# A change to a kernel

A Trainium2 kernel in Tile. Each change is traced through the code before it is run; then its result is given, and at the end why.

## The inputs

From the reference program:

~~~python
kernel_name = 'mk_adj_preln_d4_adj_64_d51e58'
~~~

The reference program's inputs, by name, type and shape:

~~~text
x: float32 [16, 1024, 64]
adj: float32 [16, 1024, 1024]
nodemask: bool [16, 1024]
L0_gnn_kernel: float32 [64, 64]
L1_gnn_W: float32 [64, 256]
L1_gnn_b: float32 [64]
L2_gnn_W1: float32 [64, 128]
L2_gnn_b1: float32 [128]
L2_gnn_W2: float32 [128, 64]
L2_gnn_b2: float32 [64]
L3_gnn_weight: float32 [64, 64]
L3_gnn_bias: float32 [64]
~~~

## The kernel

This version passes the check below. Parts that the changes do not touch are left out, as marked.

~~~python
import heapq
from contextlib import ExitStack
import numpy as np
import concourse.bass as bass
import concourse.tile as tile
from concourse import mybir
from concourse.bass import ds
from concourse.masks import make_identity
F32 = mybir.dt.float32
F16 = mybir.dt.float16
BF16 = mybir.dt.bfloat16
F8 = mybir.dt.float8e4
# ... lines 13 to 19 left out
P = 128
N = 1024
T = N // P
HT = T // 2
F = 64
H = 128
K = 16
TG = 2
E = 8
# ... lines 29 to 38 left out
ROW_BUFS = 5
PASSES = 3
PERIOD = 474.0
LATER = dict(
    graph=-2909.0, rank=-1697.0, lists=-2440.0, table=-1118.0, layer1=688.0, sort=610.0, out=2073.0
# ... lines 44 to 51 left out
def packed():
    parts = [(r, s, k) for s in range(T) for k, r in enumerate(rows_of(s)) if r < P]
    out = []
    for r, s, k in sorted(parts, reverse=True):
        for g in out:
            at = sum(x[3] for x in g)
            if at + r <= P:
                g.append((s, k, at, r))
                break
        else:
            out.append([(s, k, 0, r)])
# ... lines 63 to 80 left out
def _sizes(side, known):
    axes, inside = [], None
    for word in side.replace("(", " ( ").replace(")", " ) ").split():
        if word == "(":
            inside = []
        elif word == ")":
            axes.append(inside)
            inside = None
        elif inside is None:
            axes.append([word])
        else:
            inside.append(word)
    return axes
def rearranged(shape, pattern, known):
    left, right = (_sizes(x, known) for x in pattern.split("->"))
    known = dict(known)
    for n, names in zip(shape, left):
# ... lines 98 to 101 left out
class Noted:
    def __init__(self, base, shape, make, dtype=None):
        self.base, self.shape, self.make = base, tuple(shape), make
        self.dtype = dtype or base.dtype
    def view(self, shape, f, dtype=None):
        return Noted(self.base, shape, lambda: f(self.make()), dtype or self.dtype)
    def bitcast(self, dtype):
        size = mybir.dt.size
        n = self.shape[-1] * size(self.dtype) // size(dtype)
        return self.view((*self.shape[:-1], n), lambda t: t.bitcast(dtype), dtype)
    def __getitem__(self, key):
        shape = np.broadcast_to(np.int8(0), self.shape)[key].shape
        return self.view(shape, lambda t: t[key])
    def rearrange(self, pattern, **known):
        shape = rearranged(self.shape, pattern, known)
        return self.view(shape, lambda t: t.rearrange(pattern, **known))
    def unsqueeze(self, axis):
        shape = self.shape[:axis] + (1,) + self.shape[axis:]
# ... lines 120 to 124 left out
class Base:
    def __init__(self, dtype, psum=False, room=None, loose=False):
        self.dtype, self.psum, self.room, self.loose = dtype, psum, room, loose
        self.tile, self.writers, self.readers, self.users = None, [], [], []
class PlanPool:
    def __init__(self, plan, pool, bufs, psum):
        self.plan, self.pool, self.bufs, self.psum = plan, pool, bufs, psum
        self.rooms = {}
    def tile(self, shape, dtype, name, tag=None, bufs=None):
        tag = tag or name
        bufs = bufs or self.bufs
        room = self.rooms.setdefault(tag, [])
        base = Base(dtype, self.psum, (room, len(room), bufs))
        room.append(base)
        def make():
            if base.tile is None:
                base.tile = self.pool.tile(list(shape), dtype, name=name, tag=tag, bufs=bufs)
            return base.tile
        return Noted(base, shape, make)
class Step:
    __slots__ = (
        "at", "engine", "f", "args", "kw", "cost", "land", "after", "batch", "stage", "start", "end",
    )
class Plan:
# ... lines 149 to 154 left out
    def fixed(self, tile, dtype, loose=False):
        base = Base(dtype, loose=loose)
        return Noted(base, tile.shape, lambda: tile)
    def note(self, engine, op, args, kw):
        s = Step()
        s.at, s.engine, s.f, s.args, s.kw = len(self.steps), engine, op, args, kw
        outs = [kw["out"] if "out" in kw else args[0]]
        if kw.get("accum_out") is not None:
            outs.append(kw["accum_out"])
        ins = [x for x in (*args, *kw.values()) if isinstance(x, Noted)]
        ins = [x for x in ins if not any(x is o for o in outs)]
        s.cost, s.land = cost(engine, op, outs[0], ins, kw)
        s.batch, s.stage = self.batch, self.stage
        after = {}
        def wait(step, ends):
            after[step] = after.get(step, False) or ends
        for x in ins:
            for w in x.base.writers:
                wait(w, True)
        for x in outs:
            if not isinstance(x, Noted) or x.base.loose:
                continue
            b = x.base
# ... lines 178 to 188 left out
        for x in ins:
            x.base.readers.append(s)
            x.base.users.append(s)
        for x in outs:
            if isinstance(x, Noted) and not x.base.loose:
                b = x.base
                if b.readers:
                    b.writers, b.readers = [], []
                b.writers.append(s)
                b.users.append(s)
        after.pop(s, None)
        s.after = list(after.items())
        self.steps.append(s)
    def listed(self, links, want):
        left, ready = [0] * len(self.steps), [0.0] * len(self.steps)
        start, done = [0.0] * len(self.steps), []
        for after in links:
# ... lines 206 to 210 left out
        for i, n in enumerate(left):
            if not n:
                heapq.heappush(wait[engine[i]], (0.0, want[i], i))
        while len(done) < len(self.steps):
            best = None
            for e, at in enumerate(free):
# ... lines 217 to 220 left out
                if t is not None and (best is None or t < best[0]):
# ... lines 222 to 226 left out
            done.append(i)
# ... lines 228 to 233 left out
    def order(self):
        steps = self.steps
        on, back = ([[] for _ in steps] for _ in range(2))
        alone = [0.0] * len(steps)
        for s in steps:
            for a, ends in s.after:
                if ends:
                    lag = a.land + (self.CROSS if a.engine != s.engine else 0.0)
                else:
                    lag = 0.0 if a.engine == s.engine else -a.cost
                on[a.at].append((s.at, lag))
                back[s.at].append((a.at, lag))
                if a.batch == s.batch:
                    t = alone[a.at] + (a.cost + a.land if ends else 0.0)
                    alone[s.at] = max(alone[s.at], t)
        want = [alone[s.at] + s.batch * PERIOD + LATER[s.stage] for s in steps]
        best = None
        for n in range(PASSES):
            start, done = self.listed(on, want)
            length = max(t + s.cost + s.land for t, s in zip(start, steps))
            if best is None or length < best[0]:
                best = length, start, done
            late = [-(t + s.cost) for t, s in zip(start, steps)]
            late, _ = self.listed(back, late)
            want = [-(t + s.cost) for t, s in zip(late, steps)]
        self.length, start, done = best
        for t, s in zip(start, steps):
            s.start, s.end = t, t + s.cost
        return [steps[i] for i in done]
    def issue(self):
        def real(x):
            return x.make() if isinstance(x, Noted) else x
        for s in self.order():
            f = getattr(getattr(self.nc, s.engine), s.f)
            f(*[real(x) for x in s.args], **{k: real(x) for k, x in s.kw.items()})
class PlanEngine:
    def __init__(self, plan, name):
        self.plan, self.name = plan, name
    def __getattr__(self, op):
        return lambda *args, **kw: self.plan.note(self.name, op, args, kw)
def cost(engine, op, out, ins, kw):
    size = {id(x): int(np.prod(x.shape[1:])) for x in (out, *ins)}
    n = max(size.values())
    wide = [x for x in (out, *ins) if isinstance(x, Noted) and size[id(x)] > 1]
    narrow = all(x.dtype in (BF16, F16) for x in wide)
    psum = any(x.base.psum for x in wide)
# ... lines 280 to 286 stand in the diff
            return (0.08 if narrow else 0.17), 0.25
        if any(getattr(x, "dtype", None) in (BF16, F16) for x in (*wide, *kw.values())):
            return max(0.06, n * 0.28e-3), 0.25
        return max(0.1, n * 2.1e-3), 0.25
    if engine == "scalar":
        pointers = sum(isinstance(kw.get(x), Noted) for x in ("scale", "bias"))
        more = 0.15 if kw.get("accum_out") is not None else 0.0
        return 0.09 + 0.84e-3 * n + (0.0, 0.053, 0.187)[pointers] + more, 0.1
    if engine == "gpsimd":
        return 0.3, 0.1
    if op == "bn_stats":
        return 0.067 + 1.045e-3 * size[id(ins[0])], 0.1
    if op == "max_index":
        return 1.24, 0.1
    if op in ("tensor_scalar", "tensor_copy") and not psum:
        return 0.067 + (0.35e-3 if narrow else 0.53e-3) * n, 0.1
    if op == "tensor_tensor" and narrow and not psum and n < N:
        return 0.067 + 0.7e-3 * n, 0.1
    if op == "tensor_tensor_scan":
        n = 2 * n
    return 0.067 + 1.045e-3 * n, 0.1
# ... lines 308 to 315 stand in the diff
        self.tc, self.nc, self.ins, self.out = tc, tc.nc, ins, out
        self.B = ins["x"].shape[0]
    def constants(self, pool, work, psum):
        nc, ins = self.nc, self.ins
        ident = pool.tile([P, P], F32, name="ident")
        make_identity(nc, ident)
        ident_bf = pool.tile([P, P], BF16, name="ident_bf")
        nc.vector.tensor_copy(ident_bf, ident)
        off_diag = pool.tile([P, P], BF16, name="off_diag")
        nc.vector.tensor_scalar(off_diag, ident, -1.0, 1.0, ALU.mult, ALU.add)
        self.ident, self.ident_bf, self.off_diag = ident, ident_bf, off_diag
        io = work.tile([P, N], I32, name="io")
        nc.gpsimd.iota(io, pattern=[[-1, N]], base=N, channel_multiplier=0)
        self.keys = pool.tile([P, N], F16, name="keys")
        nc.vector.tensor_copy(self.keys, io)
        ik = work.tile([P, K], I32, name="ik")
        nc.gpsimd.iota(ik, pattern=[[1, K]], base=0, channel_multiplier=0)
        self.ranks = pool.tile([P, K], F32, name="ranks")
        nc.vector.tensor_copy(self.ranks, ik)
        self.eps = pool.tile([P, 1], F32, name="eps")
        nc.vector.memset(self.eps, 1e-5)
        self.ones = pool.tile([P, 1], F32, name="ones")
        nc.vector.memset(self.ones, 1.0)
        wbd = pool.tile([P, 6, P], F32, name="wbd")
        nc.vector.memset(wbd, 0.0)
        for n, w in ((0, ins["L0_gnn_kernel"]), (5, ins["L3_gnn_weight"])):
            nc.sync.dma_start(out=wbd[0:F, n, 0:F], in_=w)
            nc.scalar.dma_start(out=wbd[F:P, n, F:P], in_=w)
        wd = work.tile([F, 4, 2, F], F32, name="wd")
        for h in range(2):
            nc.sync.dma_start(
                out=wd[:, :, h, :], in_=ins["L1_gnn_W"].rearrange("o (k f) -> o k f", f=F)
            )
        for k in range(4):
            ps = psum.tile([P, F], F32, name="ps", tag="tr")
            nc.tensor.transpose(ps, wd[:, k].rearrange("o h f -> o (h f)"), ident[0:F, 0:F])
            nc.vector.tensor_copy(wbd[0:F, 1 + k, 0:F], ps[0:F])
            nc.vector.tensor_copy(wbd[F:P, 1 + k, F:P], ps[F:P])
        self.wbd = wbd
        w1 = pool.tile([P, 2, H], F32, name="w1")
# ... lines 356 to 371 left out
        for name in ("L1_gnn_b", "L2_gnn_b2", "L3_gnn_bias"):
            rest = work.tile([1, F], F32, name="bias_rest")
            nc.sync.dma_start(out=rest, in_=ins[name].rearrange("(o f) -> o f", o=1))
            t = pool.tile([3, F], BF16, name=f"parts_{name}")
            for n in range(3):
                part = work.tile([1, F], BF16, name=f"bias_part{n}")
                nc.vector.tensor_copy(part, rest)
                nc.sync.dma_start(out=t[n : n + 1, :], in_=part)
                if n < 2:
                    left = work.tile([1, F], F32, name=f"bias_left{n}")
# ... lines 382 to 384 left out
        rows = self.B * T
        m8 = work.tile([rows, P], ins["nodemask"].dtype, name="m8")
        nc.sync.dma_start(out=m8, in_=ins["nodemask"].rearrange("b (t p) -> (b t) p", p=P))
        mf = work.tile([rows, P], F32, name="mf")
        nc.vector.tensor_copy(mf, m8)
        ps = psum.tile([P, rows], F32, name="ps_m", tag="tr")
        nc.tensor.transpose(ps, mf, ident[0:rows, 0:rows])
        self.mask = pool.tile([P, rows], F32, name="mask")
        nc.vector.tensor_copy(
            self.mask.rearrange("p (b q h) -> p b q h", b=self.B, h=2),
            ps.rearrange("p (b h q) -> p b q h", b=self.B, h=2),
        )
        self.over = pool.tile([P, rows], F32, name="over")
    def counted(self, pool, work, name, shape, pattern, base=0, step=0, dtype=F32):
        n = int(np.prod(shape))
        io = work.tile([P, n], I32, name=f"{name}_i")
        view = io if len(pattern) == 1 else io.rearrange(
            "p (a b) -> p a b", b=pattern[-1][1]
        )
        self.nc.gpsimd.iota(view, pattern=pattern, base=base, channel_multiplier=step)
        out = pool.tile([P, *shape], dtype, name=name)
        flat = out if len(shape) == 1 else out.rearrange("p a b -> p (a b)")
        self.nc.vector.tensor_copy(flat, io)
        return out
    def sorted_constants(self, pool, work, psum):
        nc = self.nc
        self.unit = pool.tile([P, 1], F32, name="unit")
        nc.vector.memset(self.unit, 1.0)
        self.quarter = pool.tile([P, 1], F32, name="quarter")
        nc.vector.memset(self.quarter, 0.25)
        self.ones8 = pool.tile([P, E], F32, name="ones8")
        nc.vector.memset(self.ones8, 1.0)
        self.ones8_bf = pool.tile([P, E], BF16, name="ones8_bf")
        nc.vector.memset(self.ones8_bf, 1.0)
        self.ones_bf = pool.tile([P, P], BF16, name="ones_bf")
        nc.vector.memset(self.ones_bf, 1.0)
        self.numbers = pool.tile([P, N + E], F16, name="numbers")
        io = work.tile([P, N], I32, name="numbers_i", tag="io")
        nc.gpsimd.iota(io, pattern=[[1, N]], base=0, channel_multiplier=0)
        nc.vector.tensor_copy(self.numbers[:, 0:N], io)
        nc.vector.memset(self.numbers[:, N : N + E], 4.0 * N)
        d = self.counted(work, work, "col_row", [P], [[1, P]], step=-1)
        self.upper = pool.tile([P, P], BF16, name="upper")
        nc.vector.tensor_scalar(self.upper, d, 0.0, None, ALU.is_gt)
        self.classes = self.counted(pool, work, "classes", [C], [[1, C]])
        self.starts = self.counted(pool, work, "starts", [T + 1], [[P, T + 1]])
        kv = self.counted(work, work, "kv", [T * C], [[-1, T], [T, C]])
        w = T * C
        ps = psum.tile([w, P], F32, name="kvt", tag="tr")
        nc.tensor.transpose(ps, kv, self.ident)
        kvt = work.tile([w, 1], F32, name="kvt_sb")
# ... lines 436 to 441 stand in the diff
            nc.vector.tensor_copy(
                self.given[:, b * T : (b + 1) * T, 0], node.rearrange("p a b -> p (a b)")
            )
        nc.vector.tensor_copy(self.given[:, :, 1], self.mask)
        place = self.counted(work, work, "place_of", [T], [[P, T]], step=1)
        self.caps = pool.tile([P, T], F32, name="caps")
        nc.vector.memset(self.caps, 0.0)
        for r in ROWS:
            nc.vector.scalar_tensor_tensor(
                self.caps, place, float(r), self.caps, ALU.is_lt, ALU.add
            )
        self.closed = pool.tile([P, T + 1, E], F32, name="closed")
        nc.vector.memset(self.closed, float(N))
        for k, r in enumerate(ROWS):
            for out, at in (
                ((self.closed[:, 0, k : k + 1], place[:, 0:1]),
                 (self.closed[:, 2 : T + 1, k], place[:, 1:T]))
                if k < E
                else ((self.closed[:, 1, k - E : k - E + 1], place[:, 0:1]),)
            ):
                nc.vector.tensor_scalar(out, at, float(r), float(N), ALU.is_ge, ALU.mult)
        self.taus = pool.tile([P, 3, T], F32, name="taus")
        for n, (tau, _) in enumerate(TAUS):
            nc.vector.memset(self.taus[:, n, :], tau)
        self.big = pool.tile([P, F], F32, name="big")
        nc.vector.memset(self.big, BIG)
        self.rows = [pool.tile([P, N + E], F32, name=f"row{n}") for n in range(ROW_BUFS)]
        self.high = [pool.tile([P, N + E], F32, name=f"high{n}") for n in range(1)]
        for r in self.rows + self.high:
            nc.vector.memset(r[:, N : N + E], 1.0)
        self.tables = [
            self.p_tables.tile([N + 1, F], F32, name=f"table{n}") for n in range(3)
        ]
        for t in self.tables:
            nc.sync.dma_start(out=t[N : N + 1, :], in_=self.big[0:1, :])
    def pool(self, ctx, name, bufs, space=None):
        kw = {} if space is None else {"space": space}
        return ctx.enter_context(self.tc.tile_pool(name=name, bufs=bufs, **kw))
    def graph_pools(self, ctx, name, rows):
        self.p_row = self.pool(ctx, f"{name}_rows", rows)
        self.p_nb = self.pool(ctx, f"{name}_nb", T)
# ... lines 483 to 485 left out
    def pools(self, ctx, name, deep):
        def pool(what, bufs, space=None):
# ... lines 488 to 492 left out
        self.ps_tr = pool("ps_tr", 2, PSUM)
# ... lines 494 to 498 left out
    def feat(self, name, tag, bufs):
        if self.phase:
            tag, bufs = name, FAST_BUFS[self.phase][name]
# ... lines 502 to 530 left out
    def product(self, at, u, plus_self):
        nc = self.nc
        ps = self.ps_prod.tile([P, HT * P], F32, name="prod")
        for j in range(T):
            for h in range(2):
                rows = ps[h * F : (h + 1) * F, :]
                steps = [(rows, at[:, j, h * HT * P : (h + 1) * HT * P])]
                if plus_self and j // HT == h:
                    q = j % HT
                    steps.insert(j == 0, (rows[:, q * P : (q + 1) * P], self.ident))
                for n, (dst, rhs) in enumerate(steps):
# ... lines 542 to 549 left out
        nc.scalar.copy(out, ps)
        return out
    def times(self, ps, ft, n, start=True, stop=True, one_group=False):
# ... lines 553 to 561 left out
        ps = self.ps_node.tile([P, T, F], F32, name="node")
# ... lines 563 to 567 left out
    def feature_major(self, x):
        ps = self.ps_node.tile([P, HT * P], F32, name="featm", tag="node")
# ... lines 570 to 573 left out
        self.nc.scalar.copy(out, ps)
        return out
    def sorted_slots(self, cur, n, inner, other, p=1):
        nc = self.nc
        while p < n:
            k = p
            while k >= 1:
# ... lines 581 to 583 left out
                lo = 0 if k == p else k * inner
                mid = [
                    x[:, :, lo : width - lo].rearrange(
# ... lines 587 to 593 left out
                if lo:
                    nc.scalar.copy(b[:, :, 0:lo], a[:, :, 0:lo])
                    nc.scalar.copy(b[:, :, width - lo : width], a[:, :, width - lo : width])
# ... lines 597 to 600 left out
    def rank_weights(self, out, ranks, count, tmp):
        nc = self.nc
        for n, (tau, wt) in enumerate(TAUS):
# ... lines 604 to 610 left out
    def graph(self, b, mask):
        nc = self.nc
        at = self.p_at.tile([P, T, N], F32, name="at")
        rs = self.p_small.tile([P, T], F32, name="rs")
        nbs, rems = [], []
        for g in range(2):
            cums = []
            m = self.p_small.tile([P, HT], F32, name="m")
            for q in range(HT):
# ... lines 620 to 629 left out
                for half in range(2):
                    ps = self.ps_tr.tile([P, HT, P], F32, name="tr", tag="tr")
# ... lines 632 to 637 left out
                    else:
                        nc.scalar.copy(dst, ps)
# ... lines 640 to 646 left out
                nbs.append(nb)
                cums.append(cum)
# ... lines 649 to 663 left out
            for q in range(HT):
# ... lines 665 to 667 left out
                nc.vector.scalar_tensor_tensor(
                    rem, away, dist[:, q : q + 1], nbs[g * HT + q], ALU.is_equal, ALU.mult
                )
                rems.append(rem)
        return at, rs, nbs, rems
    def neighbours(self, nbs, rems, over, key_all=None):
        nc = self.nc
        first = self.p_small.tile([P, T, K], F32, name="first")
        for t in range(T):
# ... lines 677 to 681 left out
            base = self.p_m.tile([P, N], F16, name="base")
            nc.vector.tensor_tensor(base, nbs[t], rems[t], ALU.subtract)
            nc.vector.tensor_tensor(base, base, self.keys, ALU.mult)
            key = self.p_m.tile([P, N], F16, name="key") if key_all is None else key_all[:, slot(t), :]
            nc.vector.scalar_tensor_tensor(key, ps, -2.0 * N, base, ALU.mult, ALU.add)
# ... lines 687 to 692 left out
            if key_all is not None:
# ... lines 694 to 696 left out
        idx = self.p_small.tile([P, T, K], U32, name="idx")
        nc.vector.tensor_scalar(idx, first, -1.0, float(N), ALU.mult, ALU.add)
# ... lines 699 to 707 left out
        return idx, weights
    def quantiles(self, h, idx, weights, table):
        nc = self.nc
        agg = self.activations("agg")
        for g in range(T // TG):
# ... lines 713 to 715 left out
            av = a.rearrange("p (t k f) -> p t k f", t=TG, f=F)
            for q in range(TG):
                s = g * TG + q
                nc.scalar.copy(av[:, q, K - 1, :], h[:, s, :])
                for k in range(K - 1):
                    nc.gpsimd.indirect_dma_start(
                        out=av[:, q, k, :],
                        out_offset=None,
                        in_=table,
                        in_offset=bass.IndirectOffsetOnAxis(ap=idx[:, s, k : k + 1], axis=0),
# ... lines 726 to 729 left out
            o = b if s is a else a
# ... lines 731 to 751 left out
        for at in range(0, width, 8):
# ... lines 753 to 765 left out
    def any_node(self, pool, psum, name, over):
        nc = self.nc
        n = over.shape[1]
        ps = psum.tile([1, n], F32, name=f"{name}_any", tag="tr")
        nc.tensor.matmul(ps, lhsT=self.ones, rhs=over, start=True, stop=True)
# ... lines 771 to 773 left out
    def sort_all(self, h, key_all, over, agg):
        nc, tc = self.nc, self.tc
        with tc.tile_pool(name="all", bufs=1) as pool:
            table = self.p_dram.tile([F, N], F32, name="table_f")
            ht = self.feature_major(h)
            for half in range(2):
                nc.sync.dma_start(
                    out=table[:, half * HT * P : (half + 1) * HT * P],
# ... lines 782 to 784 left out
            nc.gpsimd.iota(io, pattern=[[1, N]], base=0, channel_multiplier=0)
            ranks = pool.tile([P, N], F32, name="ranks_n")
            nc.vector.tensor_copy(ranks, io)
            flags = self.any_node(pool, self.ps_tr, "slots", over)
            where, many = self.marked(pool, "slots", flags, T)
            many = nc.values_load(many[0:1, 0:1], min_val=0, max_val=T)
            with tc.For_i(0, many) as i:
                s = nc.values_load(where[0:1, ds(i, 1)], min_val=0, max_val=T - 1)
                near = pool.tile([P, N], F32, name="near")
                nc.vector.tensor_copy(
                    near, key_all.rearrange("p s n -> p (s n)")[:, ds(s * N, N)]
                )
                nc.vector.tensor_scalar(near, near, 0.0, None, ALU.is_gt)
                count = pool.tile([P, 1], F32, name="count_n")
                nc.vector.tensor_reduce(count, near, AX.X, ALU.add)
# ... lines 800 to 803 left out
                nc.vector.tensor_scalar(near, near, -1.0, -BIG, ALU.add, ALU.mult)
                got = pool.tile([P, F], F32, name="got")
                for c in range(0, F, CG):
                    a = pool.tile([P, CG * N], F32, name="all_a")
                    b = pool.tile([P, CG * N], F32, name="all_b")
                    rows = [x.rearrange("p (c n) -> p c n", n=N) for x in (a, b)]
                    nc.sync.dma_start(
                        out=rows[0],
                        in_=table[c : c + CG, :]
# ... lines 813 to 815 left out
                    nc.vector.tensor_tensor(
                        rows[0], rows[0], near.unsqueeze(1).to_broadcast([P, CG, N]), ALU.max
                    )
                    res = self.sorted_slots(a, N, 1, b)
                    v = rows[res is b]
# ... lines 821 to 825 left out
    def redo(self):
        nc, tc = self.nc, self.tc
        with ExitStack() as ctx:
            pool = self.pool(ctx, "redo", 1)
            self.pools(ctx, "redo", False)
            flags = self.any_node(pool, self.ps_tr, "batches", self.over)
# ... lines 832 to 847 left out
    def fast_pools(self, ctx):
        def pool(what, bufs, space=None):
            made = self.pool(ctx, f"fast_{what}", bufs, space)
            return Phased(self, PlanPool(self.plan, made, bufs, space is PSUM))
# ... lines 852 to 859 left out
        self.ps_tr = pool("ps_tr", 2, PSUM)
        self.ps = pool("ps", 1, PSUM)
# ... lines 862 to 865 left out
    def bank(self, kind, shape=(P, T, F)):
        return self.ps.tile(shape, F32, name=kind, tag="node" if self.phase == "_0" else kind)
    def fast_graph(self, b):
        nc = self.nc
        at = self.p_at.tile([P, T, N], F8, name="at")
        n1 = self.p_lists.tile([P, T], F32, name="n1")
        found = self.p_lists.tile([P, T, E], U32, name="found")
        for t in range(T):
            s = slot(t)
            full = self.rows[(b * T + t) % len(self.rows)]
# ... lines 876 to 880 left out
            ps = self.ps_tr.tile([P, T, P], BF16, name="tr")
# ... lines 882 to 885 left out
            nc.scalar.copy(at[:, :, t * P : (t + 1) * P], ps, saturate=False)
# ... lines 887 to 891 left out
    def by_degree(self, b, n1, found):
# ... lines 893 to 897 left out
        nc.vector.tensor_tensor(
# ... lines 899 to 901 left out
            ALU.is_equal,
# ... lines 903 to 905 left out
        tb_ps = self.ps_tr.tile([P, HT * P], F32, name="tb", tag="tr")[0:w, 0:P]
        nc.tensor.matmul(tb_ps, lhsT=hot_flat, rhs=self.ones_bf, start=True, stop=True)
        tb = p.tile([w, P], BF16, name="tb_sb")
        nc.scalar.copy(tb, tb_ps)
        ps = self.ps_tr.tile([P, HT * P], F32, name="ranks", tag="tr")
        flat = ps[:, 0:w]
        ps = flat.rearrange("p (s c) -> p s c", s=T)
# ... lines 913 to 929 left out
        place = p.tile([P, T], F16, name="place")
        nc.vector.scalar_tensor_tensor(place, nth, -float(P), rank, ALU.mult, ALU.add)
        there = self.p_lists.tile([P, T, P], F16, name="there", bufs=1)
        nc.vector.tensor_tensor(
            there,
            over_tiles(self.numbers[:, 0:P]),
            place.unsqueeze(2).to_broadcast([P, T, P]),
            ALU.is_equal,
# ... lines 938 to 940 left out
        nc.scalar.copy(pay[:, :, E], n1)
        nc.scalar.copy(pay[:, :, E + 1 : PAY], self.given[:, b * T : (b + 1) * T, :])
# ... lines 943 to 950 left out
        ps = self.ps_tr.tile([P, HT * P], F32, name="sorted", tag="tr")
        ps = ps[:, 0 : T * PAY].rearrange("p (s c) -> p s c", s=T)
# ... lines 953 to 960 left out
        near = self.p_lists.tile([P, T + 1, E], F32, name="near")
        nc.scalar.copy(near[:, 0, :], ps[:, 0, 0:E])
        nc.scalar.copy(near[:, 2 : T + 1, :], ps[:, 1:T, 0:E])
        meta = self.p_lists.tile([P, 3, T], F32, name="meta", bufs=3)
        nc.scalar.copy(meta, ps[:, :, E:PAY].rearrange("p s c -> p c s"))
        return near, meta
    def dilated(self, b, near, meta):
# ... lines 968 to 984 left out
        nc.vector.scalar_tensor_tensor(
            past, self.numbers, near[:, 0, E - 1 : E], high, ALU.is_gt, ALU.mult
# ... lines 987 to 989 left out
        nc.vector.tensor_scalar(near[:, 1, :], more, float(N), None, ALU.min)
        ones = p.tile([P, T + 1, E], F32, name="ones_found")
        nc.vector.tensor_scalar(ones, near, float(N), None, ALU.is_lt)
# ... lines 993 to 996 left out
        own = p.tile([P, T + 1, E], F32, name="own")
        for lo, hi, first in ((0, 2, 0), (2, T + 1, 1)):
            n = hi - lo
            who = node[:, first : first + 1] if n == 2 else node[:, first:T].unsqueeze(2)
            who = who.unsqueeze(2) if n == 2 else who
            nc.vector.tensor_tensor(
                own[:, lo:hi, :], near[:, lo:hi, :], who.to_broadcast([P, n, E]), ALU.is_equal
            )
        nc.vector.scalar_tensor_tensor(near, own, float(N), near, ALU.mult, ALU.max)
        nc.vector.tensor_tensor(near, near, self.closed, ALU.max)
        good = p.tile([P, T + 1, E], F32, name="good")
        nc.vector.tensor_scalar(good, near, float(N), None, ALU.is_lt)
        near16 = near[:, 0:2, :].rearrange("p g e -> p (g e)")
# ... lines 1010 to 1024 left out
        which = p.tile([P, 2], F32, name="which")
        junk = p.tile([P, 2 * E], F32, name="junk16")
        for n in range(2):
            nc.vector.scalar_tensor_tensor(
                rem[:, n, :], cum, skip[:, n : n + 1], good16, ALU.is_equal, ALU.mult
            )
            nc.vector.scalar_tensor_tensor(
                junk,
                near16,
                -FAR / N,
                rem[:, n, :],
                ALU.add,
                ALU.mult,
                accum_out=which[:, n : n + 1],
            )
        base = p.tile([P, 1], F32, name="base")
        nc.vector.tensor_scalar(base, node[:, 0:1], FAR + float(b * N * N), None, ALU.add)
        where = p.tile([P, 2], U32, name="where")
        nc.vector.scalar_tensor_tensor(
            where, which, float(N), base.to_broadcast([P, 2]), ALU.mult, ALU.add
        )
        both = p.tile([2 * DILATED, 1], U32, name="both")
        for n in range(2):
            nc.sync.dma_start(
                out=both[n * DILATED : (n + 1) * DILATED, :], in_=where[0:DILATED, n : n + 1]
            )
        hits = p.tile([2 * DILATED, 1], F32, name="hits")
        nc.gpsimd.memset(hits, 0.0)
        nc.gpsimd.indirect_dma_start(
            out=hits,
            out_offset=None,
            in_=self.ins["adj"].rearrange("b n (j o) -> (b n j) o", o=1),
            in_offset=by_row(both),
            bounds_check=self.B * N * N - 1,
            oob_is_err=False,
        )
        nc.vector.tensor_tensor(rem[:, 0, :], rem[:, 0, :], rem[:, 1, :], ALU.add)
        nc.vector.tensor_tensor(good16, good16, rem[:, 0, :], ALU.subtract)
        nc.vector.scalar_tensor_tensor(
            near16, rem[:, 0, :], float(N), near16, ALU.mult, ALU.max
        )
# ... lines 1066 to 1077 stand in the diff
        nc.vector.tensor_tensor(far, meta[:, 0, :], self.caps, ALU.is_gt)
        nc.vector.tensor_tensor(over, over, far, ALU.max)
        few = over[0 : 2 * DILATED, 0:1]
        nc.vector.tensor_tensor(few, few, hits, ALU.max)
        cnt = p.tile([P, T + 1], F32, name="cnt")
        nc.vector.tensor_reduce(cnt, good, AX.X, ALU.add)
        nc.vector.tensor_tensor(cnt[:, 1:2], cnt[:, 0:1], cnt[:, 1:2], ALU.add)
        pos = p.tile([P, 3, T], F32, name="pos")
        nc.vector.tensor_tensor(
            pos, self.taus, cnt[:, 1 : T + 1].unsqueeze(1).to_broadcast([P, 3, T]), ALU.mult
        )
        dist = p.tile([P, 3 * T, K], F32, name="dist")
        nc.vector.tensor_tensor(
            dist,
            self.ranks.unsqueeze(1).to_broadcast([P, 3 * T, K]),
            pos.rearrange("p n s -> p (n s)").unsqueeze(2).to_broadcast([P, 3 * T, K]),
            ALU.subtract,
        )
        nc.scalar.activation(dist, dist, AF.Abs)
        nc.scalar.activation(dist, dist, AF.Relu, bias=self.quarter, scale=-0.25)
        part = dist.rearrange("p (n s) k -> p n (s k)", n=3)
        weights = self.p_lists.tile([P, T, K], F32, name="weights")
        flat = weights.rearrange("p s k -> p (s k)")
        nc.vector.scalar_tensor_tensor(flat, part[:, 1], 2.0, part[:, 0], ALU.mult, ALU.add)
        nc.vector.tensor_tensor(flat, flat, part[:, 2], ALU.add)
        return idx, shared_idx, self_idx, weights
    def own(self, idx, s):
        return idx[:, 0:2, :].rearrange("p g e -> p (g e)") if s == 0 else idx[:, s + 1, :]
    def gather(self, out, table, index):
        self.nc.gpsimd.indirect_dma_start(
            out=out,
            out_offset=None,
            in_=table,
            in_offset=by_row(index),
            bounds_check=N,
            oob_is_err=False,
        )
    def fast_quantiles(self, table, lists):
        nc = self.nc
# ... lines 1117 to 1128 stand in the diff
            a = self.p_sort.tile([P, count * n * F], F32, name=f"a{n}", bufs=2)
            b = self.p_sort.tile([P, count * n * F], F32, name=f"b{n}", bufs=1)
            av = a.rearrange("p (g k f) -> p g k f", g=count, f=F)
            def place(s, k):
                return (k // n, k % n) if s == 0 else (s - lo + halves - alone, k)
            for s in range(lo, hi):
                rows = rows_of(s)
                cap = len(rows)
                empty = [k for k, r in enumerate(rows) if r < P]
                empty += range(cap + 1, n * (2 if halves and s == 0 else 1))
                while empty:
                    group, k = place(s, empty[0])
                    many = 1
                    while many < len(empty) and place(s, empty[many]) == (group, k + many):
                        many += 1
                    nc.scalar.copy(
                        av[:, group, k : k + many, :],
                        self.big.unsqueeze(1).to_broadcast([P, many, F]),
                    )
                    empty = empty[many:]
                own = self.own(idx, s)
                group, k = place(s, cap)
                self.gather(av[:, group, k, :], table, self_idx[:, s : s + 1])
                for k, r in enumerate(rows):
# ... lines 1153 to 1163 stand in the diff
                size = halves * n * F
                self.sorted_slots(r[:, 0:size], halves * n, F, o[:, 0:size], n)
            rv, ov = (x.rearrange("p (g k f) -> p g k f", g=count, f=F) for x in (r, o))
            if halves:
                w = weights[:, 0:1, 0 : halves * n].rearrange("p s (g k) -> p (s g) k", k=n)
                self.times_weights(ov[:, 0:halves], rv[:, 0:halves], w)
            self.times_weights(ov[:, halves:], rv[:, halves:], weights[:, lo + alone : hi, 0:n])
            k = n // 2
            while k > 1:
                nc.vector.tensor_tensor(
                    ov[:, :, 0:k, :], ov[:, :, 0:k, :], ov[:, :, k : 2 * k, :], ALU.add
                )
                k //= 2
            nc.vector.tensor_tensor(
                agg[:, lo + alone : hi, :], ov[:, halves:, 0, :], ov[:, halves:, 1, :], ALU.add
            )
            if halves:
                both = ov[:, 0:halves, 0, :]
                nc.vector.tensor_tensor(both, both, ov[:, 0:halves, 1, :], ALU.add)
                nc.vector.tensor_tensor(agg[:, 0, :], both[:, 0, :], both[:, 1, :], ALU.add)
        return agg
    def times_weights(self, out, x, w):
        self.nc.vector.tensor_tensor(
            out, x, w.unsqueeze(3).to_broadcast(list(out.shape)), ALU.mult
        )
    def parts(self, x):
        nc = self.nc
        rest = self.p_u.tile([P, T, F], F32, name="rest")
        lo = self.p_u.tile([P, T, F], BF16, name="lo")
        yield tops(x)
        nc.vector.tensor_tensor(rest, x, tops(x), ALU.subtract)
        yield tops(rest)
        nc.vector.tensor_tensor(lo, rest, tops(rest), ALU.subtract)
        yield lo
    def fast_product(self, at, u, plus_self):
        nc = self.nc
        ps = self.bank("prod", (P, HT * P))
        for n, part in enumerate(self.parts(u)):
            for j in range(T):
                for h in range(2):
                    nc.tensor.matmul(
# ... lines 1205 to 1213 left out
        nc.scalar.copy(out, ps)
# ... lines 1215 to 1224 left out
    def unsorted(self, agg, h, meta):
        nc = self.nc
        parts = list(self.parts(agg))
        ps = self.bank("prod", (P, HT * P))
        for s in range(T):
            back = self.p_f.tile([P, N], BF16, name="back")
            nc.vector.tensor_scalar(
                back, self.numbers[:, 0:N], meta[:, 1, s : s + 1], None, ALU.is_equal
            )
            for n, part in enumerate(parts):
# ... lines 1235 to 1245 left out
        nc.scalar.copy(out, ps)
        return out
    def graph_of(self, b, mask, over, key_all=None):
        at, rs, nbs, rems = self.graph(b, mask)
        return (at, rs, *self.neighbours(nbs, rems, over, key_all))
    def to_table(self, b, at, rs, product, table):
# ... lines 1252 to 1272 left out
        ps = self.ps_node.tile([P, T, F], F32, name="node")
# ... lines 1274 to 1286 left out
        ps = self.ps_node.tile([P, T, F], F32, name="node")
# ... lines 1288 to 1305 left out
        for half in range(2):
            nc.sync.dma_start(
                out=nodes(table[0:N, :].rearrange("(o n) f -> o n f", o=1), half),
# ... lines 1309 to 1313 left out
        ps = self.ps_node.tile([P, T, F], F32, name="node")
# ... lines 1315 to 1336 left out
        ps = self.ps_node.tile([P, T, F], F32, name="node")
# ... lines 1338 to 1343 left out
    def layers(self, b, mask, graph, redo):
        at, rs, idx, weights = graph
        table = self.p_dram.tile([N, F], F32, name="table")
        x2, h = self.to_table(b, at, rs, self.product, table)
        agg = self.quantiles(h, idx, weights, table)
# ... lines 1349 to 1351 left out
    def fast_normed(self, n, x, *factors):
# ... lines 1353 to 1366 left out
        base = p.tile([P, T], F32, name=f"norm_bias{n}")
        nc.vector.scalar_tensor_tensor(base, mean, -1.0, rstd, ALU.mult, ALU.mult)
        out = []
        for m, f in enumerate(factors):
            if f is None:
                out.append((rstd, base))
# ... lines 1373 to 1376 left out
            nc.vector.tensor_tensor(bs, base, f, ALU.mult)
            out.append((sc, bs))
        return out
    def by_node(self, out, x, func, scale, bias=None):
        for s in range(T):
            more = {} if bias is None else dict(bias=bias[:, s : s + 1])
# ... lines 1383 to 1393 left out
    def fast_to_table(self, b, at, rs, table):
# ... lines 1395 to 1411 left out
        norm, = self.fast_normed(0, x, d0)
        u = self.factor("u")
        self.by_node(u, x, AF.Relu, *norm)
        pt = self.fast_product(at, u, True)
        ps = self.bank("node")
        self.times(ps, pt, 0)
        y = self.p_x.tile([P, T, F], F32, name="y", bufs=1)
        self.by_node(y, ps, AF.Relu, d0)
        nc.vector.tensor_tensor(x, x, y, ALU.add)
        self.phase, self.plan.stage = "_1", "layer1"
        norm, = self.fast_normed(0, x, None)
        h = self.activations("h")
        self.by_node(h, x, AF.Relu, *norm)
        u = self.factor("u")
        nc.vector.tensor_tensor(u, h, over_features(d1), ALU.mult)
        ps = self.bank("node", (P, HT * P))
        for q in range(HT):
            pair = h[:, 2 * q : 2 * q + 2, :].rearrange("p h f -> p (h f)")
            nc.tensor.transpose(ps[:, q * P : (q + 1) * P], pair, self.ident)
        ht = self.factor("ft_sb").rearrange("p s f -> p (s f)")
        nc.scalar.copy(ht, ps)
        ps = self.bank("node")
        self.biased(ps, "L1_gnn_b")
        self.times(ps, ht, 1, start=False, one_group=True)
        nc.vector.tensor_tensor(x, x, ps, ALU.add)
        acc = self.bank("acc")
        for k in range(1, 4):
            pt = self.fast_product(at, u, True)
            self.times(acc, pt, 1 + k, start=k == 1, stop=k == 3, one_group=True)
            if k < 3:
                ps = self.bank("node")
                for q in range(HT):
                    nc.tensor.transpose(
                        ps[:, 2 * q : 2 * q + 2, :], pt[:, q * P : (q + 1) * P], self.ident
                    )
                u = self.factor("u")
                self.by_node(u, ps, AF.Copy, d11)
        y = self.p_x.tile([P, T, F], F32, name="y", bufs=1)
        self.by_node(y, acc, AF.Copy, d1)
        nc.vector.tensor_tensor(x, x, y, ALU.add)
        norm, = self.fast_normed(1, x, None)
# ... lines 1453 to 1459 stand in the diff
        return x, h
    def fast_to_output(self, b, at, x, ot):
        nc = self.nc
        ps = self.bank("node")
        self.biased(ps, "L2_gnn_b2")
        for half in range(2):
            pm = self.bank("prod", (H, HT * P))
            nc.tensor.matmul(pm, lhsT=self.w1[:, half, :], rhs=ot, start=True, stop=True)
            hid = self.factor("hid").rearrange("p s f -> p (s f)")
            nc.scalar.activation(hid, pm, AF.Relu, bias=self.b1)
            for q in range(HT):
                nc.tensor.matmul(
                    ps[:, 2 * q + half, :],
                    lhsT=hid[:, q * P : (q + 1) * P],
                    rhs=self.w2,
                    start=False,
                    stop=half == 1 and q == HT - 1,
                )
        y = self.p_x.tile([P, T, F], F32, name="y", bufs=1)
        mask = self.mask[:, b * T : (b + 1) * T]
        self.by_node(y, ps, AF.Copy, mask)
        nc.vector.tensor_tensor(x, x, y, ALU.add)
        norm, = self.fast_normed(1, x, None)
        u = self.factor("u")
        self.by_node(u, x, AF.Relu, *norm)
        pt = self.fast_product(at, u, False)
        ps = self.bank("node")
        self.biased(ps, "L3_gnn_bias")
        self.times(ps, pt, 5, start=False, one_group=True)
        nc.vector.tensor_tensor(x, x, ps, ALU.add)
        for half in range(2):
            nc.sync.dma_start(out=nodes(self.out[b : b + 1], half), in_=x[:, half::2, :])
    def fast(self):
        nc, plan = self.nc, self.plan
        self.overs = [
            plan.fixed(self.over[:, b * T : (b + 1) * T], F32) for b in range(self.B)
        ]
        self.rows = [plan.fixed(t, F32) for t in self.rows]
        self.high = [plan.fixed(t, F32) for t in self.high]
        self.tables = [plan.fixed(t, F32) for t in self.tables]
        self.nc = plan
        done = {}
        def first(b):
            plan.batch, plan.stage, self.phase = b, "graph", "_g"
            at, n1, found = self.fast_graph(b)
            plan.stage = "rank"
            near, meta = self.by_degree(b, n1, found)
            plan.stage = "lists"
            lists = self.dilated(b, near, meta)
            self.phase, plan.stage = "_0", "table"
            table = self.tables[b % len(self.tables)]
            x, h = self.fast_to_table(b, at, n1, table)
            done[b] = at, table, lists, meta, x, h
        def second(b):
            plan.batch, plan.stage, self.phase = b, "sort", "_b"
            at, table, lists, meta, x, h = done.pop(b)
            agg = self.fast_quantiles(table, lists)
# ... lines 1517 to 1524 left out
        self.phase, self.nc = "", nc
        with self.tc.manual_schedule():
            plan.issue()
    def run(self):
        tc = self.tc
        with ExitStack() as ctx:
            const = ctx.enter_context(tc.tile_pool(name="const", bufs=1))
            self.p_tables = self.pool(ctx, "tables", 1, DRAM)
            with ExitStack() as inner:
                more = self.pool(inner, "more_const", 1)
                with tc.tile_pool(name="cwork", bufs=1) as work, tc.tile_pool(
                    name="cpsum", bufs=2, space=PSUM
                ) as psum:
                    self.constants(const, work, psum)
                    self.sorted_constants(more, work, psum)
# ... lines 1540 to 1546 left out
def kernel(**inputs):
# ... lines 1548 to 1551 left out
    for name in _INS:
        a = np.ascontiguousarray(inputs[name])
        if a.dtype == np.bool_:
            a = a.view(np.uint8)
        arrays[f"in_{name}_dram"] = a
        aps[name] = nc.dram_tensor(
            f"in_{name}_dram", a.shape, mybir.dt.from_np(a.dtype), kind="ExternalInput"
# ... lines 1559 to 1564 left out
~~~

## The check

Each version is built for the chip and then run in the instruction-level simulator with its race detector on. The run must end, and the outputs must be finite and agree with the reference within bounds. A version can fail by a data race, a semaphore race, a deadlock, NaN or inf, wrong values, a read of memory that it has not written, or a refusal by the build. The simulator fills memory that was never written with NaN and refuses most reads of bytes that still belong to an earlier tile. Tile gives a tile its slot at its first write; tiles of one tag take their slots in the order in which the code first writes them, while other ready work may be reordered; a deadlock over slots is found when the kernel is built.

## Change 1, to the kernel above

~~~diff
--- before.py
+++ after.py
@@ -280,7 +280,7 @@
     if op == "indirect_dma_start":
         return 1.45, 1.5 if out.shape[-1] < N else 3.5
     if op == "dma_start":
-        return 0.1, 2.2 if n < N else 3.6
+        return 0.35 if n == N else 0.5, 2.2 if n < N else 3.6
     if engine == "tensor":
         n = size[id(out)]
         if op == "transpose":
@@ -308,8 +308,9 @@
 class Phased:
     def __init__(self, kernel, pool):
         self.kernel, self.pool = kernel, pool
-    def tile(self, shape, dtype, name, tag=None, **kw):
-        return self.pool.tile(shape, dtype, name=name, tag=(tag or name) + self.kernel.phase, **kw)
+    def tile(self, shape, dtype, name, tag=None, phase=None, **kw):
+        tag = (tag or name) + (self.kernel.phase if phase is None else phase)
+        return self.pool.tile(shape, dtype, name=name, tag=tag, **kw)
 class Kernel:
     phase = ""
     def __init__(self, tc, ins, out):
@@ -436,6 +437,9 @@
         nc.vector.tensor_copy(kvt, ps[:, 0:1])
         self.before = pool.tile([w, w], BF16, name="before")
         nc.vector.tensor_scalar(self.before, kv[0:w, :], kvt, None, ALU.is_lt)
+        d = self.counted(work, work, "col_past", [3 * P], [[1, 3 * P]], base=-P, step=-1)
+        self.shift = pool.tile([P, 3 * P], F32, name="shift")
+        nc.vector.tensor_scalar(self.shift, d, 0.0, None, ALU.is_equal)
         node = self.counted(work, work, "node_of", [HT, 2], [[P, HT], [HT * P, 2]], step=1)
         self.given = pool.tile([P, self.B * T, 2], F16, name="given")
         for b in range(self.B):
@@ -1066,12 +1070,18 @@
         idx = self.p_lists.tile([P, T + 1, E], U32, name="idx")
         nc.vector.tensor_copy(idx, near)
         shared = packed()
+        ps = self.ps_tr.tile([P, HT * P], F32, name="shared", tag="tr")[:, 0 : len(shared)]
+        for g, group in enumerate(shared):
+            for n, (s, k, at, r) in enumerate(group):
+                nc.tensor.matmul(
+                    ps[:, g : g + 1],
+                    lhsT=self.shift[0:r, P - at : 2 * P - at],
+                    rhs=self.own(near, s)[0:r, k : k + 1],
+                    start=n == 0,
+                    stop=n == len(group) - 1,
+                )
         shared_idx = self.p_lists.tile([P, len(shared)], U32, name="shared_idx")
-        for g, group in enumerate(shared):
-            for s, k, at, r in group:
-                nc.sync.dma_start(
-                    out=shared_idx[at : at + r, g : g + 1], in_=self.own(idx, s)[0:r, k : k + 1]
-                )
+        nc.scalar.copy(shared_idx, ps)
         self_idx = self.p_lists.tile([P, T], U32, name="self_idx")
         nc.scalar.copy(self_idx, node)
         far = p.tile([P, T], F32, name="far")
@@ -1117,12 +1127,24 @@
         idx, shared_idx, self_idx, weights = lists
         agg = self.activations("agg")
         shared = packed()
-        staged = []
+        pieces, banks = {}, []
         for g, group in enumerate(shared):
             t = self.p_lists.tile([P, F], F32, name=f"staged{g}", bufs=1)
-            r = sum(x[3] for x in group)
-            self.gather(t[0:r, :], table, shared_idx[0:r, g : g + 1])
-            staged.append(t)
+            rows = sum(x[3] for x in group)
+            self.gather(t[0:rows, :], table, shared_idx[0:rows, g : g + 1])
+            for s, k, at, r in group:
+                n = len(pieces) % T
+                if n == 0:
+                    banks.append(self.ps_tr.tile([P, HT * P], F32, name="piece", tag="tr", phase="_g"))
+                piece = banks[-1][0:r, n * F : (n + 1) * F]
+                nc.tensor.matmul(
+                    piece,
+                    lhsT=self.shift[0:rows, P + at : P + at + r],
+                    rhs=t[0:rows, :],
+                    start=True,
+                    stop=True,
+                )
+                pieces[s, k] = piece
         for lo, hi, n, halves in WIDTHS:
             alone = halves > 0
             count = hi - lo + halves - alone
@@ -1153,11 +1175,10 @@
                     if r == P:
                         group, i = place(s, k)
                         self.gather(av[:, group, i, :], table, own[:, k : k + 1])
-            for t, members in zip(staged, shared):
-                for s, k, at, r in members:
-                    if lo <= s < hi:
-                        group, i = place(s, k)
-                        nc.sync.dma_start(out=av[0:r, group, i, :], in_=t[at : at + r, :])
+            for (s, k), piece in pieces.items():
+                if lo <= s < hi:
+                    group, i = place(s, k)
+                    nc.scalar.copy(av[0 : piece.shape[0], group, i, :], piece)
             r = self.sorted_slots(a, n, F, b)
             o = b if r is a else a
             if halves:
@@ -1453,7 +1474,7 @@
         h = self.activations("h2")
         self.by_node(h, x, AF.Relu, *norm)
         for half in range(2):
-            nc.sync.dma_start(
+            nc.scalar.dma_start(
                 out=nodes(table[0:N, :].rearrange("(o n) f -> o n f", o=1), half),
                 in_=h[:, half::2, :],
             )
~~~

### Trace

1. Hunks in order.
 - `cost`: an issue estimate for `dma_start`; numbers only.
 - `Phased.tile`: new `phase` argument that changes the tag suffix.
 - `sorted_constants`: new `self.shift`, [128, 384] F32, in `more_const`, with a temporary `col_past`.
 - `dilated`: index DMAs replaced by F32 matmuls into a `tr_g` bank, then one ScalarE copy to `shared_idx`.
 - `fast_quantiles`: every staged gather feeds matmuls into `piece` banks, tag `tr_g`.
 - The copies into `av` move from sync DMA to ScalarE reads of PSUM.
 - `fast_to_table`: the `h2` to `table` writes are issued from scalar instead of sync.

2. Cost hunk. `0.35 if n == N else 0.5, 2.2 if n < N else 3.6` parses as a pair, so `s.cost, s.land = cost(...)` unpacks. Dependencies in `s.after` do not use it; only the order among ready steps moves. For the new matmul with a [128,1] output, `wide` is empty. `any(...)` over `kw.values()` sees F32, booleans and no BF16, giving 0.1. No exception arises.

3. `phase`. In `dilated` the phase is still "_g" (`first` sets "_0" only afterwards), so tag `tr` becomes `tr_g`. In `second` the phase is "_b", and `phase="_g"` gives the same `tr_g`. The pool is `pool("ps_tr", 2, PSUM)`, so no new tag and no new bank appear. [P, HT*P] F32 is 512 words = 2048 bytes, one bank.

4. `shift`. The iota gives c - 128 - p, and `is_equal` 0 gives 1 at c = 128 + p. It is written by VectorE in the constant phase and read afterwards as a raw tile, as `self.ident` is. Persistent growth is 1536 bytes per partition. The temporary growth is 1536 for `col_past_i` plus 1536 for `col_past` in `work`, whose pool closes at the end of the constants. The full total cannot be formed.

5. Index shift in `dilated`. `lhsT=self.shift[0:r, P - at : 2 * P - at]`: column j is c = 128 - at + j, equal to 128 + p when j = p + at. With at = 0 row p lands on p; with at = 100, r = 20, rows 0..19 land on 100..119. Since at + r <= 128, none is lost. The slice spans 128 columns, within 0..256. Output is `ps[:, g : g + 1]`, all 128 partitions. Both operands start at partition 0 and are F32.

6. Does accumulation keep earlier members? `start=n == 0` clears the bits for the bank on all four quadrants, and writes column g on all 128 partitions. Later members find column g set and add zeros outside their own rows. Group g+1 starts after group g has stopped in note order and clears bits only; the Trainium skill's PSUM page says the data stays. Correctness needs the plan to keep PE writers of one base in order. The deciding lines 178 to 188 are left out, but `fast_product` and `acc` accumulations in one base carry the same need, so nothing printed points to a break.

7. Values. `near` holds integers, and one nonzero product per output gives them exactly in fp32. Unused rows of a group receive 0, not unwritten bytes, so `nc.scalar.copy(shared_idx, ps)` reads written PSUM everywhere. An F32 to U32 ScalarE copy is the form of `nc.scalar.copy(self_idx, node)`. `near` is not written again after `idx` in the printed lines.

8. Piece shift. `lhsT=self.shift[0:rows, P + at : P + at + r]`: column j has its one at p = at + j, so piece row j is `t[at + j]`. Last case at + r = 128 ends at column 256 of 384. `t[0:rows]` is contiguous because `at` is the running sum, so all contracted rows are gather targets.

9. Can 0 times something poison a piece? A contraction now mixes all rows of `t`, so one NaN row would spread. Masked indices are N, which read table row N, written from `self.big`; finite BIG times 0 is 0. An index above N would be dropped by `bounds_check=N` and leave the row. Earlier, such a row was itself copied into `av` and sorted. A stale row left by an earlier gather of finite rows is finite, and 0 times it is 0. No added NaN source is shown.

10. How many banks do pieces hold at once? All pieces are noted before any reader, so a third bank would be written before the first bank's copies are noted. `ROWS` and `rows_of` are partly unseen. `caps` and `closed` treat ROWS[k] as the global count of nodes whose entry k is used, over `place` = 128 s + p. Each k then ends inside at most one tile, giving at most one r < P piece per k. Tile 0 has 16 places at most, one taken by self at `cap`, so at most 15 pieces. `len(pieces) % T` opens banks at pieces 0 and 8: two banks, equal to the two slots. The suspicion of a slot cycle closes on that count.

11. Do held banks block the graph phase? The next `tr_g` tile after bank 0 and bank 1 must await bank 0's ScalarE copies. Those copies need PE pieces, `a` slots and earlier batches' sorting, all noted earlier. Every dependency points backwards in note order, and `second(b)` finishes noting its copies before another `first` notes a `tr_g` tile. `order` lists a topological order. Inverting two neighbouring tiles leaves two slots, each freed by earlier work. No cycle appears.

12. PSUM access. Piece n uses columns 64n..64n+63, n = 7 ending at 512. Each `start=True` clears bits but leaves earlier pieces' data. ScalarE readers wait for `x.base.writers`, hence for every piece of the bank, and the banks are not written again until released, so PE and ScalarE do not meet in one bank. ScalarE may read PSUM and write SBUF.

13. Overwrite of the BIG fill. `empty` contains each k with r < P, so ScalarE fills 128 partitions and then `nc.scalar.copy(av[0 : piece.shape[0], ...], piece)` writes 0:r. Both now sit on one engine. If the plan let writers of `a` swap, BIG could overwrite data; the rule sits in the omitted lines. The fill is noted first and has the shorter chain, while the piece copy waits for two gather stages and PE. `sorted_slots` waits for all writers. Tile adds the same-engine wait.

14. `for (s, k), piece in pieces.items(): if lo <= s < hi` covers each (s, k) once across `WIDTHS`, with the same `place` as before. The loop variable `rows` is reassigned later per s and `piece` carries its own shape, so no name leaks.

15. Table write from scalar. HWDGE is legal from scalar, and source and destination are plain F32. The destination is the `fixed` table, whose gathers wait on its writers, and whose writes wait on earlier readers; ordering is by completion semaphores, not by queue. The sync to scalar move breaks none of these.

16. Weighing. No failure follows from the printed lines. The riskiest new access is the pair of `piece` banks held in `tr_g`, closed by at most 15 partial pieces against `len(pieces) % T` and two slots. Residual doubt lies with same-engine writer order in lines 178 to 188 and the 1.5 KiB of constant growth. The forecast is a pass.

Verdict before the run: it passes the check (chance of passing: 77 in 100).

### Result

The version passed the check.

## Why change 1 passed

A near version deadlocked:

~~~text
DeadlockException: Deadlock detected!
Tile piece_1618 (needed by I-1619, InstMatmult from kernel.py::268) is waiting for a slot of tag 'tr_g' of pool 'fast_ps_tr' (bufs=2); all of that tag's slots are held by piece_1577, piece_1607.
If the tiles on a line above must be live at the same time, raise bufs= for their tag or give some of them another tag.
  line 1582, in kernel: with tile.TileContext(nc) as tc:
~~~

From that version to this one:

~~~diff
--- before.py
+++ after.py
@@ -1134,5 +1134,5 @@
             self.gather(t[0:rows, :], table, shared_idx[0:rows, g : g + 1])
             for s, k, at, r in group:
-                n = len(pieces) % HT
+                n = len(pieces) % T
                 if n == 0:
                     banks.append(self.ps_tr.tile([P, HT * P], F32, name="piece", tag="tr", phase="_g"))
@@ -1475,5 +1475,5 @@
         self.by_node(h, x, AF.Relu, *norm)
         for half in range(2):
-            nc.sync.dma_start(
+            nc.scalar.dma_start(
                 out=nodes(table[0:N, :].rearrange("(o n) f -> o n f", o=1), half),
                 in_=h[:, half::2, :],
~~~

The riskiest place is the set of `piece` banks in `fast_quantiles`. All pieces are noted in the first loop, and `nc.scalar.copy(av[0 : piece.shape[0], group, i, :], piece)` is noted only in the later `WIDTHS` loop. Every bank is therefore live until copies that come after all banks have been asked for. The pool is `pool("ps_tr", 2, PSUM)`, so tag `tr_g` can hold two such banks and no third.

The line that keeps this right is `n = len(pieces) % T`. With T = 8, a bank of 512 F32 takes eight pieces of F = 64, and two banks take sixteen. The self entry leaves at most 15 index entries in tile 0. If each entry ends in one tile, as `closed` suggests, there are at most 15 pieces, with banks opened at pieces 0 and 8.

The near version had `% HT`, with HT = 4. It opened a bank at every fourth piece, 0, 4 and 8 among them, each at most half used. The message shows that third request: `piece_1618` waits for a slot of `tr_g` while `piece_1577` and `piece_1607` hold both. So at least nine pieces exist. The build stopped there, and nothing reached a chip. The deciding rule, two slots against the banks live together, comes from the code and the message. The pass settles nothing about a chip, which was not run.

The trace in hindsight. The forecast was right. Step 10 decided it: pieces are noted before their readers, banks open "at pieces 0 and 8", and two slots hold them. The recount agrees. The bound in step 10 rests partly on a guess, since `ROWS` and `rows_of` are left out. Steps 6 and 13 lean on the left-out ordering lines of `note`. The result settles, for this build and simulator run, the slot cycle, the 1536 bytes of `shift`, the fill against the piece copy, and the values carried through the F32 matmuls.

To carry over. When all tiles of a rotating PSUM tag must be live at the same time, as when the copies out of them can run only after all have been written, count the pieces and divide by the pieces per bank; the number of banks must not exceed the tag's slots.
